# Graph transformer layer with edge softmax, linear attention and mixture of experts

A Trainium2 kernel in raw Bass, and a series of changes to it. Each change is traced through the code, then its result is given.

The kernel runs as a sequence of scopes: index tables, a node projection, an edge phase, a dense per-tile phase, expert routing, the expert layers and a final combine. In the edge phase the `STEPS` groups of 512 edges go through a software pipeline written with `walk`, which issues a head, a loop unrolled by `RING` = 8 and a tail that drains the lagging blocks. Gpsimd gathers rows into `gat`, the tensor engine transposes, expands and sums through PSUM, the scalar engine takes exponentials, and the vector engine takes the running maximum, which the scalar engine stores in `lst`, and rescales and adds into `acc`. Each engine has its own instruction stream, and counting semaphores such as `msg`, `agg` and `accum` order the writes and reads of the ring slots and PSUM banks.

## The inputs

The reference program's inputs, by name, type and shape:

~~~text
x: float32 [6250, 256]
src: int32 [206250]
dst: int32 [206250]
L0_gnn_W: float32 [256, 256]
L0_gnn_att_src: float32 [8, 32]
L0_gnn_att_dst: float32 [8, 32]
L0_gnn_bias: float32 [256]
L0_mix_Wqkv: float32 [768, 256]
L0_mix_ln1_g: float32 [256]
L0_mix_ln1_b: float32 [256]
L0_mix_W1: float32 [256, 256]
L0_mix_b1: float32 [256]
L0_mix_W2: float32 [256, 256]
L0_mix_b2: float32 [256]
L0_mix_ln2_g: float32 [256]
L0_mix_ln2_b: float32 [256]
L0_ffn_gate_w: float32 [256, 16]
L0_ffn_gate_b: float32 [16]
L0_ffn_w1: float32 [16, 256, 512]
L0_ffn_b1: float32 [16, 512]
L0_ffn_w2: float32 [16, 512, 256]
L0_ffn_b2: float32 [16, 256]
L0_ffn_gamma: float32 [256]
L0_ffn_beta: float32 [256]
~~~

## The kernel

This version passes the check below. Parts that the changes do not touch are left out, as marked.

~~~python
from contextlib import ExitStack
import concourse.bass as bass
from concourse import mybir
F32 = mybir.dt.float32
I32 = mybir.dt.int32
U32 = mybir.dt.uint32
ALU = mybir.AluOpType
ACT = mybir.ActivationFunctionType
AX = mybir.AxisListType
P = 128
N = 6250
D = 256
H = 8
C = D // H
CW = C + 1
ROW = H * CW
NT = -(-N // P)
NPAD = NT * P
E = 206250
J = 4
SE = J * P
STEPS = (E + NT * (SE - 1)) // SE
EPAD = E + SE
EC = -(-E // P)
PAD_DST = 1000000
X = 16
F = 512
XT = (2 * NPAD + X * (P - 1)) // P
NEG = -1.0e30
LN_EPS = 1e-5
RING = 8
CHUNK = 41
STEPS_PAD = -(-STEPS // CHUNK) * CHUNK
def walk(eng, count, lag, unroll, body, head=1):
    full = count // unroll - head
    for t in range(head * unroll):
        body(t, t % unroll, lambda l, t=t: 0 <= t - l < count)
    if full > 0:
        with eng.Fori(head, head + full) as u:
            for s in range(unroll):
                body(u * unroll + s, s, lambda l: True)
    for t in range((head + full) * unroll, count + lag):
        body(t, t % unroll, lambda l, t=t: 0 <= t - l < count)
def await_count(eng, sem, value, tick=None):
    if isinstance(value, int):
        if value > 0:
            eng.wait_ge(sem, value)
        return
    eng.wait_ge(sem, value)
    if tick is not None:
        eng.sem_inc(tick, 1)
def gps_kernel(nc, x, edges, gW, att_src, att_dst, gbias, wqkvT, ln1g, ln1b, w1T, b1, w2T, b2, ln2g, ln2b,
               gate_w, gate_b, ew1, eb1, ew2, eb2, gamma, beta, out):
    dram = lambda name, shape, dt=F32: nc.dram_tensor(name, shape, dt, kind="Internal").ap()
    table = dram("gather_table", (NPAD, ROW))
    xn_d = dram("xn_rows", (NPAD, D))
    x2_d = dram("x2_rows", (NPAD, D))
    slots_d = dram("slot_rows", (XT * P, D))
    eout_d = dram("expert_rows", (XT * P, D))
    with ExitStack() as whole:
        sb = lambda name, shape, dt=F32, ctx=whole: ctx.enter_context(nc.sbuf_tensor(name, shape, dt))
        sp_tick = whole.enter_context(nc.semaphore("sp_ticks"))
        dve_tick = whole.enter_context(nc.semaphore("dve_ticks"))
        ident = sb("ident", [P, P])
        mhalf = sb("mhalf", [P, 1])
        iota_n = sb("iota_n", [P, P])
        ones = sb("ones", [P, P])
        lower = sb("lower", [P, P])
        valid = sb("valid", [P, NT])
        adst = sb("adst", [P, NT, H])
        acc = sb("acc", [P, NT, ROW])
        kvb = sb("kvb", [P, 2, P + 4])
        top_v = sb("top_v", [P, NT, 2])
        top_i = sb("top_i", [P, NT, 2])
        slot = sb("slot", [P, NT, 2], I32)
        wtop = sb("wtop", [P, NT, 2])
        texp = sb("texp", [1, XT], I32)
        tile_f = sb("tile_f", [P, STEPS_PAD])
        tile_i = sb("tile_i", [1, STEPS_PAD], I32)
        start_i = sb("start_i", [1, STEPS_PAD], I32)
        with ExitStack() as ctx:
            s = lambda name, shape, dt=F32: sb("t_" + name, shape, dt, ctx)
            dst_i = s("dst_i", [P, EC], I32)
            dst_f = s("dst_f", [P, EC])
            less = s("less", [P, EC])
            part = s("part", [P, NT + 1])
            below = s("below", [P, NT + 1])
            cnt = s("cnt", [P, NT])
            cnt_i = s("cnt_i", [P, NT], I32)
            cumt = s("cumt", [P, NT])
            fst = s("fst", [P, NT])
            dfst = s("dfst", [P, NT])
            stepno_i = s("stepno_i", [P, STEPS_PAD], I32)
            stepno = s("stepno", [P, STEPS_PAD])
            mask = s("mask", [P, CHUNK, NT])
            nodetile = s("nodetile", [P, STEPS_PAD])
            offs = s("offs", [P, STEPS_PAD])
            iota_i = s("iota_i", [P, P], I32)
            ps = ctx.enter_context(nc.psum_tensor("t_ps", [P, 512], F32))
            loaded = ctx.enter_context(nc.semaphore("dst_loaded"))
            made = ctx.enter_context(nc.semaphore("constants_made"))
            summed = ctx.enter_context(nc.semaphore("counts_summed"))
            chain = ctx.enter_context(nc.semaphore("table_ops"))
# ... lines 104 to 108 left out
            def _(pool):
# ... lines 110 to 114 left out
                pool.iota(iota_i[:, :], [[1, P]], base=0, channel_multiplier=0).then_inc(made, 1)
                pool.iota(stepno_i[:, :], [[1, STEPS_PAD]], base=0, channel_multiplier=0).then_inc(made, 1)
                pool.wait_ge(made, 7)
                pool.affine_select(out=ident[:, :], in_=ident[:, :], compare_op=ALU.not_equal, fill=1.0,
# ... lines 119 to 124 left out
            def _(dve):
                done = [0]
                def link(ins):
                    done[0] += 1
                    ins.then_inc(chain, 1)
                    dve.wait_ge(chain, done[0])
                link(dve.memset(acc[:, :, :], 0.0))
                link(dve.memset(part[:, :], 0.0))
                dve.wait_ge(made, 10)
# ... lines 134 to 150 left out
                link(dve.tensor_tensor(dfst[:, 0:NT - 1], fst[:, 1:NT], fst[:, 0:NT - 1], ALU.subtract))
                for q in range(STEPS_PAD // CHUNK):
                    at = slice(q * CHUNK, (q + 1) * CHUNK)
                    m = mask[:, :, 0:NT - 1]
                    link(dve.tensor_tensor(m, stepno[:, at].unsqueeze(2).to_broadcast([P, CHUNK, NT - 1]),
                                           cumt[:, 0:NT - 1].unsqueeze(1).to_broadcast([P, CHUNK, NT - 1]),
                                           ALU.is_ge))
                    link(dve.tensor_reduce(nodetile[:, at], m, AX.X, ALU.add))
                    link(dve.tensor_tensor(m, m, dfst[:, 0:NT - 1].unsqueeze(1).to_broadcast([P, CHUNK, NT - 1]),
                                           ALU.mult))
                    link(dve.tensor_reduce(offs[:, at], m, AX.X, ALU.add))
                link(dve.tensor_scalar(tile_f[:, :], nodetile[:, :], float(P), None, ALU.mult))
                link(dve.tensor_copy(tile_i[:, :], nodetile[0:1, :]))
                link(dve.tensor_scalar(offs[:, :], offs[:, :], fst[:, 0:1], None, ALU.add))
                link(dve.scalar_tensor_tensor(offs[:, :], stepno[:, :], float(SE), offs[:, :], ALU.mult, ALU.add))
# ... lines 166 to 171 left out
        with ExitStack() as ctx:
            s = lambda name, shape, dt=F32: sb("n_" + name, shape, dt, ctx)
            gw_sb = s("gw", [P, 2, D])
            wg = s("wg", [P, 2, ROW + H])
            prod = s("prod", [P, 2, D])
            attb = s("attb", [P, 2, D])
# ... lines 178 to 184 left out
            rstd = s("rstd", [P, 2, 1])
            rows = s("rows", [P, 2, ROW])
            ek = s("ek", [P, 2, D])
            rk = s("rk", [P, 2, D])
# ... lines 189 to 191 left out
            pT = ctx.enter_context(nc.psum_tensor("n_pT", [P, 2, 512], F32))
            pG = ctx.enter_context(nc.psum_tensor("n_pG", [P, 512], F32))
            pK = ctx.enter_context(nc.psum_tensor("n_pK", [P, 2, 512], F32))
            pKV = ctx.enter_context(nc.psum_tensor("n_pKV", [P, 2, 512], F32))
            sem = lambda n: ctx.enter_context(nc.semaphore("n_" + n))
# ... lines 197 to 209 left out
                def body(t, k, on):
                    if on(0):
                        await_count(pool, norm, 4 * t + 3)
                        pool.tensor_tensor(rstd[:, k, :], ve[:, k, :], mhalf[:, :], ALU.pow).then_inc(rooted, 1)
# ... lines 214 to 220 left out
                def body(t, k, on):
                    if on(0):
                        await_count(sp, norm, 4 * (t - 2) + 4, sp_tick)
                        sp.dma_start(xt[:, k, :], x[bass.ds(t * P, P), :]).then_inc(x_in[k], 16)
                    if on(1):
                        k = (k - 1) % 2
                        await_count(sp, norm, 4 * (t - 1) + 4, sp_tick)
                        sp.dma_start(xn_d[bass.ds((t - 1) * P, P), :], xn[:, k, :]).then_inc(xn_out[k], 16)
                        await_count(sp, evac, 4 * (t - 1) + 1, sp_tick)
                        sp.dma_start(table[bass.ds((t - 1) * P, P), :], rows[:, k, :]).then_inc(row_out[k], 16)
# ... lines 231 to 253 left out
                def body(t, k, on):
                    if on(0):
                        await_count(dve, x_in[k], 8 * (t - k) + 16)
                        dve.bn_stats(st[:, k, :], xt[:, k, :]).then_inc(norm, 1)
                        await_count(dve, norm, 4 * t + 1, dve_tick)
                        dve.bn_aggr(mv[:, k, :], st[:, k, :]).then_inc(norm, 1)
                        await_count(dve, norm, 4 * t + 2)
                        dve.tensor_scalar(ve[:, k, :], mv[:, k, 1:2], LN_EPS, None, ALU.add).then_inc(norm, 1)
                        await_count(dve, rooted, t + 1)
                        await_count(dve, xn_out[k], 8 * (t - k - 2) + 16)
                        await_count(dve, tr, t - 1)
                        dve.tensor_scalar(xn[:, k, :], xt[:, k, :], mv[:, k, 0:1], rstd[:, k, :],
                                          ALU.subtract, ALU.mult).then_inc(norm, 1)
                    if on(1):
                        t, k = t - 1, (k - 1) % 2
                        await_count(dve, kact, 3 * t + 2)
                        await_count(dve, kvsum, t - 1)
                        dve.scalar_tensor_tensor(kf[:, k, :], ek[:, k, :], 1.0, rk[:, k, :], ALU.min,
                                                 ALU.add).then_inc(kdone, 1)
# ... lines 273 to 282 left out
            def _(pe):
# ... lines 284 to 287 left out
                def body(t, k, on):
# ... lines 289 to 305 left out
                    if on(1):
# ... lines 307 to 312 left out
                        last.then_inc(kvsum, 1)
                walk(pe, NT, 1, 2, body, head=2)
                for c in range(2):
                    pe.matmul(pKV[:, c, 0:P + 1], zero[:, 0:P], zero[:, :], start=False, stop=True,
                              skip_group_check=True).then_inc(kvsum, 1)
            @block.scalar
            def _(act):
                def body(t, k, on):
                    if not on(0):
                        return
                    await_count(act, tr, t + 1)
                    await_count(act, kproj, t - 1)
                    act.activation(xnT[:, k, :, :].rearrange("p c n -> p (c n)"), pT[:, k, 0:2 * P],
                                   ACT.Copy).then_inc(trc, 1)
                    await_count(act, proj, t + 1)
                    await_count(act, row_out[k], 8 * (t - k - 2) + 16)
                    act.activation(rows[:, k, :], pG[:, 0:ROW], ACT.Copy).then_inc(evac, 1)
                    act.activation(adst[:, bass.ds(t, 1), :], pG[:, ROW:ROW + H].unsqueeze(1), ACT.Copy).then_inc(evac, 1)
                    await_count(act, kproj, t + 1)
                    await_count(act, kdone, t - 1)
                    act.activation(ek[:, k, :], pK[:, k, 0:D], ACT.Exp).then_inc(kact, 1)
                    act.activation(rk[:, k, :], pK[:, k, 0:D], ACT.Relu).then_inc(kact, 1)
                    await_count(act, kvsum, t - 1)
                    act.activation(vv[:, k, :, 0:P], pK[:, k, D:2 * D].rearrange("p (c n) -> p c n", c=2),
                                   ACT.Copy).then_inc(kact, 1)
                    act.activation(vv[:, k, 0, P:P + 1], valid[:, bass.ds(t, 1)], ACT.Copy).then_inc(evac, 1)
                    act.activation(vv[:, k, 1, P:P + 1], valid[:, bass.ds(t, 1)], ACT.Copy).then_inc(evac, 1)
                walk(act, NT, 0, 2, body, head=2)
                act.wait_ge(evac, 4 * NT)
        with ExitStack() as ctx:
            s = lambda name, shape, dt=F32: sb("e_" + name, shape, dt, ctx)
            pair = s("pair", [P, RING, 2, J], I32)
            gat = [s(f"gat{k}", [P, J, ROW]) for k in range(RING)]
            dloc = s("dloc", [P, RING, J])
            hot = s("hot", [P, RING, J, P])
# ... lines 348 to 353 left out
            zb = s("zb", [P, RING, J, H + 1])
            big = s("big", [P, 1])
            pen = s("pen", [P, RING, J])
            mc4 = s("mc4", [P, RING, J, H])
            mc = s("mc", [P, RING, H])
# ... lines 359 to 361 left out
            dr = s("dr", [P, RING, H])
            rr = s("rr", [P, RING, H])
            ze = s("ze", [P, RING, J, H])
            le = s("le", [P, RING, J, H])
# ... lines 366 to 368 left out
            pX = ctx.enter_context(nc.psum_tensor("e_pX", [P, 2, 512], F32))
            pH = ctx.enter_context(nc.psum_tensor("e_pH", [P, 512], F32))
            pL = ctx.enter_context(nc.psum_tensor("e_pL", [P, 512], F32))
            pM = ctx.enter_context(nc.psum_tensor("e_pM", [P, 512], F32))
            pD = ctx.enter_context(nc.psum_tensor("e_pD", [P, 512], F32))
            pA = ctx.enter_context(nc.psum_tensor("e_pA", [P, 2, 512], F32))
            sem = lambda n: ctx.enter_context(nc.semaphore("e_" + n))
            pair_in = [sem(f"pair_in{k}") for k in range(RING)]
            rows_in = [sem(f"rows_in{k}") for k in range(RING)]
            init, absent, stated = sem("init"), sem("absent"), sem("maxima_stored")
            local, scan, upd, shift, msg, accum = (sem("one_hot"), sem("segment_max"), sem("max_updated"),
                                                   sem("shifted"), sem("messages"), sem("accumulated"))
            dscaled, rowcopy, lastcopy, factor, expd = (sem("dst_scaled"), sem("rows_copied"), sem("last_copied"),
                                                        sem("rescale_factor"), sem("exponentials"))
            turned, lastT, tomax, expand, agg = (sem("turned"), sem("last_turned"), sem("chunk_max"),
                                                 sem("expanded"), sem("aggregated"))
            ptick, etick, dtick = sem("pool_ticks"), sem("pe_ticks"), sem("dve_ticks")
            block = ctx.enter_context(nc.Block())
            UPD = 6
            @block.sync
            def _(sp):
                def body(t, k, on):
                    start = sp.value_load(start_i[0:1, bass.ds(t, 1)], min_val=0, max_val=E)
                    await_count(sp, local, 2 * (t - RING) + 1, sp_tick)
                    await_count(sp, rows_in[k], 8 * (t - k - RING) + 64, sp_tick)
                    sp.dma_start(pair[:, k, :, :],
                                 edges[:, bass.ds(start, SE)].rearrange("a (p j) -> p a j", p=P)).then_inc(pair_in[k], 16)
                walk(sp, STEPS, 0, RING, body)
            @block.gpsimd
            def _(pool):
                def body(t, k, on):
                    await_count(pool, pair_in[k], 2 * (t - k) + 16, ptick)
                    await_count(pool, agg, t - RING + 1, ptick)
                    for j in range(J):
                        pool.indirect_dma_start(gat[k][:, j, :], None, table,
                                                bass.IndirectOffsetOnAxis(pair[:, k, 0, j:j + 1], 0)
                                                ).then_inc(rows_in[k], 16)
                walk(pool, STEPS, 0, RING, body)
                for k in range(RING):
                    pool.wait_ge(rows_in[k], 64 * ((STEPS + RING - 1 - k) // RING))
            def heads(k):
                return gat[k][:, :, :].rearrange("p j (h c) -> p j h c", h=H)
            @block.vector
            def _(dve):
                dve.memset(diff[:, :, :], -1.0e25).then_inc(init, 1)
                dve.memset(zb[:, :, :, :], 1.0).then_inc(init, 1)
                dve.memset(lst[:, :, :], NEG).then_inc(init, 1)
                dve.memset(big[:, :], -NEG).then_inc(init, 1)
                dve.wait_ge(init, 4)
                at = lambda tab, i: tab[:, bass.ds(i, 1), :].rearrange("p a h -> p (a h)")
                pm = pM[:, 0:J * (H + 1)].rearrange("p (j h) -> p j h", j=J)
                pd = pD[:, 0:J * 2 * H].rearrange("p (j h) -> p j h", j=J)
                per_head = lambda ap: ap.rearrange("p (h c) -> p h c", h=H)
                def body(t, k, on):
                    t1, k1 = t - 1, (k - 1) % RING
                    t3, k3 = t - 3, (k - 3) % RING
                    t4, k4 = t - 4, (k - 4) % RING
                    t6, k6 = t - 6, (k - 6) % RING
                    if on(4):
                        await_count(dve, expand, t4 + 1)
                        dve.tensor_tensor(ze[:, k4, :, :], heads(k4)[:, :, :, C], pd[:, :, 0:H],
                                          ALU.add).then_inc(shift, 1)
                    if on(0):
                        await_count(dve, pair_in[k], 2 * (t - k) + 16)
                        await_count(dve, agg, t - RING + 1)
                        dve.tensor_scalar(dloc[:, k, :], pair[:, k, 1, :], tile_f[:, bass.ds(t, 1)], None,
                                          ALU.subtract).then_inc(local, 1)
                    if on(4):
                        await_count(dve, shift, 3 * t4 + 1)
                        dve.scalar_tensor_tensor(le[:, k4, :, :], ze[:, k4, :, :], 0.2, ze[:, k4, :, :], ALU.mult,
                                                 ALU.max).then_inc(shift, 1)
                    if on(3):
                        await_count(dve, absent, t3 + 1)
                        dve.tensor_tensor(mc4[:, k3, :, :], pm[:, :, 0:H],
                                          pen[:, k3, :].unsqueeze(2).to_broadcast([P, J, H]),
                                          ALU.subtract).then_inc(upd, 1)
                    if on(4):
# ... lines 446 to 452 left out
                    if on(0):
                        await_count(dve, local, 2 * t + 1)
                        dve.tensor_tensor(hot[:, k, :, :], iota_n[:, :].unsqueeze(1).to_broadcast([P, J, P]),
                                          dloc[:, k, :].unsqueeze(2).to_broadcast([P, J, P]),
                                          ALU.is_equal).then_inc(local, 1)
                    if on(3):
                        i3 = dve.value_load(tile_i[0:1, bass.ds(t3, 1)], min_val=0, max_val=NT - 1)
                        await_count(dve, upd, UPD * t3 + 2)
                        dve.tensor_tensor(uc[:, k3, :], mc[:, k3, :], at(adst, i3), ALU.add).then_inc(upd, 1)
                    if on(1):
                        await_count(dve, rowcopy, 2 * t1 + 1)
                        dve.tensor_tensor(diff[:, k1, 1:P], drow[:, k1, 0:P - 1], drow[:, k1, 1:P],
                                          ALU.subtract).then_inc(scan, 1)
                    if on(3):
                        await_count(dve, upd, UPD * t3 + 3)
                        dve.scalar_tensor_tensor(lc[:, k3, :], uc[:, k3, :], 0.2, uc[:, k3, :], ALU.mult,
                                                 ALU.max).then_inc(upd, 1)
                    if on(1):
                        await_count(dve, scan, 3 * t1 + 1)
                        dve.tensor_tensor_scan(smax[:, k1, :], diff[:, k1, 0:P], pX[0:J * H, k1 % 2, 0:P], 0.0,
                                               ALU.add, ALU.max).then_inc(scan, 1)
                    if on(3):
                        await_count(dve, upd, UPD * t3 + 4)
                        await_count(dve, stated, t3)
                        dve.tensor_tensor(dd[:, k3, H:2 * H], at(lst, i3), lc[:, k3, :], ALU.max).then_inc(upd, 1)
                    if on(6):
                        i6 = dve.value_load(tile_i[0:1, bass.ds(t6, 1)], min_val=0, max_val=NT - 1)
                        a = acc[:, bass.ds(i6, 1), :].rearrange("p a n -> p (a n)")
                        await_count(dve, factor, 2 * t6 + 2)
                        dve.tensor_tensor(per_head(a), per_head(a),
                                          rr[:, k6, :].unsqueeze(2).to_broadcast([P, H, CW]),
                                          ALU.mult).then_inc(accum, 1)
                    if on(3):
                        await_count(dve, upd, UPD * t3 + 5)
                        dve.tensor_tensor(dr[:, k3, :], at(lst, i3), dd[:, k3, H:2 * H],
                                          ALU.subtract).then_inc(upd, 1)
                    if on(1):
                        await_count(dve, scan, 3 * t1 + 2)
                        dve.scalar_tensor_tensor(lmax[:, k1, :], diff[:, k1, 1:P + 1], 0.0, smax[:, k1, :],
                                                 ALU.is_lt, ALU.mult).then_inc(scan, 1)
                    if on(4):
                        await_count(dve, expd, 2 * t4 + 2)
                        g = heads(k4)
                        dve.tensor_tensor(g[:, :, :, 0:C], g[:, :, :, 0:C],
                                          g[:, :, :, C:CW].to_broadcast([P, J, H, C]), ALU.mult).then_inc(msg, 1)
                    if on(6):
                        await_count(dve, accum, 2 * t6 + 1)
                        await_count(dve, agg, t6 + 1)
                        dve.tensor_tensor(a, a, pA[:, k6 % 2, 0:ROW], ALU.add).then_inc(accum, 1)
                        await_count(dve, accum, 2 * t6 + 2, dtick)
                walk(dve, STEPS, 6, RING, body)
            @block.scalar
            def _(act):
                def body(t, k, on):
                    t1, k1 = t - 1, (k - 1) % RING
                    t2, k2 = t - 2, (k - 2) % RING
                    t3, k3 = t - 3, (k - 3) % RING
                    t4, k4 = t - 4, (k - 4) % RING
                    if on(0):
                        await_count(act, local, 2 * t + 1)
                        act.activation(dsc[:, k, :, :], dloc[:, k, :].unsqueeze(2).to_broadcast([P, J, H]),
                                       ACT.Copy, scale=1.0e25).then_inc(dscaled, 1)
                    if on(3):
                        i3 = act.value_load(tile_i[0:1, bass.ds(t3, 1)], min_val=0, max_val=NT - 1)
                        act.activation(dd[:, k3, 0:H], adst[:, bass.ds(i3, 1), :].rearrange("p a h -> p (a h)"),
                                       ACT.Copy).then_inc(factor, 1)
                    if on(2):
                        await_count(act, tomax, t2 + 1)
                        act.activation(pen[:, k2, :], pM[:, 0:J * (H + 1)].rearrange("p (j h) -> p j h", j=J)[:, :, H],
                                       ACT.Relu, scale=NEG, bias=big[:, :]).then_inc(absent, 1)
                    if on(4):
                        await_count(act, shift, 3 * t4 + 3)
                        act.activation(sc[:, k4, :, :], se[:, k4, :, :], ACT.Relu, scale=-1.0).then_inc(expd, 1)
                        await_count(act, expd, 2 * t4 + 1)
                        act.activation(heads(k4)[:, :, :, C], sc[:, k4, :, :], ACT.Exp, scale=-1.0).then_inc(expd, 1)
                    if on(3):
                        await_count(act, upd, UPD * t3 + 6)
                        act.activation(rr[:, k3, :], dr[:, k3, :], ACT.Exp).then_inc(factor, 1)
                        act.activation(lst[:, bass.ds(i3, 1), :].rearrange("p a h -> p (a h)"), dd[:, k3, H:2 * H],
                                       ACT.Copy).then_inc(stated, 1)
                    if on(0):
                        await_count(act, turned, 2 * t + 1)
                        act.activation(drow[:, k, :], pX[0:J * H, k % 2, P:2 * P], ACT.Copy).then_inc(rowcopy, 1)
                        await_count(act, turned, 2 * t + 2)
                        act.activation(hotT[:, k, :, :].rearrange("p j n -> p (j n)"), pH[:, :],
                                       ACT.Copy).then_inc(rowcopy, 1)
                    if on(1):
                        await_count(act, lastT, t1 + 1)
                        act.activation(zb[:, k1, :, 0:H], pL[:, 0:J * H].rearrange("p (j h) -> p j h", j=J),
                                       ACT.Copy).then_inc(lastcopy, 1)
                walk(act, STEPS, 4, RING, body)
                act.wait_ge(expd, 2 * STEPS)
            @block.tensor
            def _(pe):
# ... lines 547 to 559 left out
                def turn_last(t, k):
                    await_count(pe, scan, 3 * t + 3, etick)
                    await_count(pe, lastcopy, t, etick)
                    pe.transpose(pL[:, 0:J * H], lmax[:, k, :], ident[0:J * H, 0:J * H]).then_inc(lastT, 1)
                def chunk_max(t, k):
                    await_count(pe, lastcopy, t + 1, etick)
                    await_count(pe, upd, UPD * (t - 1) + 1, etick)
                    for j in range(J):
                        o = j * (H + 1)
                        last = pe.matmul(pM[:, o:o + H + 1], hot[:, k, j, :], zb[:, k, j, :], start=True,
                                         stop=True)
                    last.then_inc(tomax, 1)
                def expand_nodes(t, k):
                    await_count(pe, factor, 2 * t + 1, etick)
                    await_count(pe, upd, UPD * t + 5, etick)
                    await_count(pe, rowcopy, 2 * t + 2, etick)
                    await_count(pe, shift, 3 * (t - 1) + 3, etick)
                    for j in range(J):
                        o = j * 2 * H
                        last = pe.matmul(pD[:, o:o + 2 * H], hotT[:, k, j, :], dd[:, k, :], start=True,
                                         stop=True)
                    last.then_inc(expand, 1)
                def aggregate(t, k):
                    await_count(pe, msg, t + 1, etick)
                    await_count(pe, accum, 2 * (t - 2) + 2, etick)
                    for j in range(J):
                        last = pe.matmul(pA[:, k % 2, 0:ROW], hot[:, k, j, :], gat[k][:, j, :], start=(j == 0),
                                         stop=(j == J - 1))
                    last.then_inc(agg, 1)
                def body(t, k, on):
                    if on(5):
                        aggregate(t - 5, (k - 5) % RING)
                    if on(2):
                        chunk_max(t - 2, (k - 2) % RING)
                    if on(0):
                        turn(t, k)
                    if on(1):
                        turn_last(t - 1, (k - 1) % RING)
                    if on(3):
                        expand_nodes(t - 3, (k - 3) % RING)
                walk(pe, STEPS, 5, RING, body)
        with ExitStack() as ctx:
            s = lambda name, shape, dt=F32: sb("m_" + name, shape, dt, ctx)
            wq = s("wq", [P, 2, D])
            w1 = s("w1", [P, 2, D])
            w2 = s("w2", [P, 2, D])
            wgate = s("wgate", [P, 2, X])
            b1c = s("b1c", [P, 2])
            VEC = {n: s(n, [P, D]) for n in ("ln1g", "ln1b", "ln2g", "ln2b", "b2", "gbias")}
            gateb = s("gateb", [P, X])
            xt = s("xt", [P, 2, D])
            xn = s("xn", [P, 2, D])
            xnT = s("xnT", [P, 2, 2, P])
            eq = s("eq", [P, 2, 2, P])
            rq = s("rq", [P, 2, 2, P])
            qf = s("qf", [P, 2, 2, P])
            den = s("den", [P, 2, H])
            zi = s("zi", [P, 2, H])
            tt = s("tt", [P, 2, D])
# ... lines 619 to 638 left out
            ps = ctx.enter_context(nc.psum_tensor("m_ps", [P, 8, 512], F32))
            pX_, pQ, pT, p1, pH, pYY, p3, pL = (ps[:, b, :] for b in range(8))
            sem = lambda n: ctx.enter_context(nc.semaphore("m_" + n))
# ... lines 642 to 648 left out
            NV, NP_, NA = 34, 8, 7
            @block.gpsimd
            def _(pool):
                def body(t, k, on):
                    for at in (9, 21, 27):
                        await_count(pool, vec, NV * t + at)
                        pool.tensor_tensor(rstd[:, k, :], ve[:, k, :], mhalf[:, :], ALU.pow).then_inc(rooted, 1)
                walk(pool, NT, 0, 2, body)
            @block.sync
            def _(sp):
                for dst, src in ((wq, wqkvT[:, 0:D]), (w1, w1T), (w2, w2T), (wgate, gate_w)):
                    sp.dma_start(dst[:, :, :], src.rearrange("(k p) n -> p k n", p=P)).then_inc(w_in, 16)
                with nc.allow_non_contiguous_dma(reason="a bias of 256 floats, once"):
                    sp.dma_start(b1c[:, :], b1.rearrange("(k p) -> p k", p=P)).then_inc(w_in, 16)
                for n, v in (("ln1g", ln1g), ("ln1b", ln1b), ("ln2g", ln2g), ("ln2b", ln2b), ("b2", b2),
# ... lines 664 to 667 left out
                sp.dma_start(slots_d.rearrange("(t p) n -> p t n", p=P),
                             zeros[:, :].unsqueeze(1).to_broadcast([P, XT, D])).then_inc(slots_zero, 16)
                def body(t, k, on):
                    if on(0):
                        await_count(sp, vec, NV * (t - 2) + NV, sp_tick)
                        sp.dma_start(xt[:, k, :], x[bass.ds(t * P, P), :]).then_inc(x_in[k], 16)
                        sp.dma_start(xn[:, k, :], xn_d[bass.ds(t * P, P), :]).then_inc(x_in[k], 16)
                    if on(1):
                        t, k = t - 1, (k - 1) % 2
                        await_count(sp, vec, NV * t + 24, sp_tick)
                        sp.dma_start(x2_d[bass.ds(t * P, P), :], x2[:, k, :]).then_inc(x2_out[k], 16)
                walk(sp, NT, 1, 2, body)
                for k in range(2):
                    sp.wait_ge(x2_out[k], 16 * ((NT + 1 - k) // 2))
                sp.wait_ge(slots_zero, 16)
            @block.vector
            def _(dve):
                dve.memset(zeros[:, :], 0.0).then_inc(zeroed, 1)
                dve.wait_ge(w_in, 16 * 12)
                def body(t, k, on):
# ... lines 688 to 703 left out
                    for c in range(2):
                        link(dve.tensor_tensor(tt[:, k, P * c:P * c + P].rearrange("p (h c) -> p h c", h=4),
                                               pt[:, c, 0:P].rearrange("p (h c) -> p h c", h=4),
                                               zi[:, k, 4 * c:4 * c + 4].unsqueeze(2).to_broadcast([P, 4, C]),
                                               ALU.mult))
                    link(dve.tensor_tensor(x1p[:, k, :], tt[:, k, :], xn[:, k, :], ALU.add))
# ... lines 710 to 719 left out
                    affine(x1[:, k, :], x1p[:, k, :], VEC["ln1g"], VEC["ln1b"])
                    a = acc[:, bass.ds(t, 1), :].rearrange("p a n -> p (a n)")
                    ah = hd(a)
                    link(dve.tensor_scalar(gden[:, k, :], ah[:, :, C], 1e-16, None, ALU.add))
                    link(dve.reciprocal(zi[:, k, :], gden[:, k, :]))
                    link(dve.tensor_tensor(hd(gnn[:, k, :]), ah[:, :, 0:C],
                                           zi[:, k, :].unsqueeze(2).to_broadcast([P, H, C]), ALU.mult))
                    link(dve.tensor_tensor(gnn[:, k, :], gnn[:, k, :], VEC["gbias"][:, :], ALU.add))
                    link(dve.scalar_tensor_tensor(nb[:, k, :], gnn[:, k, :], 0.0, xt[:, k, :], ALU.max, ALU.add))
# ... lines 729 to 795 left out
            def _(act):
                act.wait_ge(w_in, 16 * 12)
                def body(t, k, on):
                    if not on(0):
                        return
                    both = lambda ap: ap[:, k, :, :].rearrange("p c n -> p (c n)")
                    await_count(act, pes, NP_ * t + 1)
                    act.activation(both(xnT), pX_[:, 0:D], ACT.Copy).then_inc(acts, 1)
                    await_count(act, pes, NP_ * t + 2)
                    act.activation(both(eq), pQ[:, 0:D], ACT.Exp).then_inc(acts, 1)
                    act.activation(both(rq), pQ[:, 0:D], ACT.Relu).then_inc(acts, 1)
                    await_count(act, pes, NP_ * t + 4)
                    act.activation(both(x1T), p1[:, 0:D], ACT.Copy).then_inc(acts, 1)
                    await_count(act, pes, NP_ * t + 5)
                    for c in range(2):
                        act.activation(hT[:, k, c, :], pH[:, P * c:P * c + P], ACT.Gelu, bias=b1c[:, c:c + 1]).then_inc(acts, 1)
                    await_count(act, pes, NP_ * t + 7)
                    act.activation(both(x3T), p3[:, 0:D], ACT.Copy).then_inc(acts, 1)
                walk(act, NT, 0, 2, body)
                act.wait_ge(acts, NA * NT)
        with ExitStack() as ctx:
# ... lines 817 to 833 left out
            R = 4
            stage = [s(f"stage{k}", [P, D]) for k in range(R)]
            sidx = [s(f"sidx{k}", [P, 2], I32) for k in range(R)]
            pr = ctx.enter_context(nc.psum_tensor("r_pr", [P, 4, 512], F32))
            sem = lambda n: ctx.enter_context(nc.semaphore("r_" + n))
# ... lines 839 to 843 left out
            HALF = 25 * X
            @block.vector
            def _(dve):
# ... lines 847 to 886 left out
                def body(t, k, on):
                    await_count(dve, scattered[k], (t - k - R) * (32 // R) + 32, dtick)
                    dve.tensor_copy(sidx[k][:, :], slot[:, bass.ds(t, 1), :].rearrange("p a n -> p (a n)")
                                    ).then_inc(idx_staged, 1)
# ... lines 891 to 903 left out
                def body(t, k, on):
                    await_count(act, scattered[k], (t - k - R) * (32 // R) + 32, atick)
                    act.activation(stage[k][:, :], acc[:, bass.ds(t, 1), 0:D].rearrange("p a n -> p (a n)"),
                                   ACT.Copy).then_inc(rows_staged, 1)
# ... lines 908 to 910 left out
                def body(t, k, on):
                    await_count(pool, rows_staged, t + 1, tick)
                    await_count(pool, idx_staged, t + 1, tick)
                    for c in range(2):
                        pool.indirect_dma_start(slots_d, bass.IndirectOffsetOnAxis(sidx[k][:, c:c + 1], 0),
                                                stage[k][:, :], None).then_inc(scattered[k], 16)
# ... lines 917 to 919 left out
        with ExitStack() as ctx:
            s = lambda name, shape, dt=F32: sb("x_" + name, shape, dt, ctx)
            R = 4
# ... lines 923 to 930 left out
            pT = ctx.enter_context(nc.psum_tensor("x_pT", [P, 2, 512], F32))
            pH = ctx.enter_context(nc.psum_tensor("x_pH", [P, 2, 512], F32))
            pY = ctx.enter_context(nc.psum_tensor("x_pY", [P, 2, 512], F32))
            sem = lambda n: ctx.enter_context(nc.semaphore("x_" + n))
# ... lines 935 to 941 left out
            UN = R
# ... lines 943 to 947 left out
                def body(t, k, on):
                    e = sp.value_load(texp[0:1, bass.ds(t, 1)], min_val=0, max_val=X - 1)
                    await_count(sp, prod, t - R + 1, sp_tick)
                    sp.dma_start(xs[:, k, :], slots_d[bass.ds(t * P, P), :]).then_inc(in_[k], 16)
                    sp.dma_start(w1e[:, k, :, :], ew1[bass.ds(e, 1), :, :].rearrange("a (k p) f -> p (a k) f", p=P)
                                 ).then_inc(in_[k], 16)
                    sp.dma_start(w2e[:, k, :, :], ew2[bass.ds(e, 1), :, :].rearrange("a (k p) f -> p (a k) f", p=P)
                                 ).then_inc(in_[k], 16)
# ... lines 956 to 986 left out
            def _(act):
                act.wait_ge(b_in, 32)
                def body(t, k, on):
                    if on(0):
                        await_count(act, turned, t + 1)
                        await_count(act, hid, t - R + 1)
                        act.activation(xsT[:, k % R, :, :].rearrange("p c n -> p (c n)"), pT[:, k % 2, 0:D],
                                       ACT.Copy).then_inc(tcopied, 1)
                    if on(1):
                        t1, q, b = t - 1, (k - 1) % R, (k - 1) % 2
                        e = act.value_load(texp[0:1, bass.ds(t1, 1)], min_val=0, max_val=X - 1)
                        await_count(act, prod, t1 - R + 2, atick2)
                        await_count(act, hid, t1 + 1, atick2)
                        for o in range(4):
                            act.activation(hT[:, q, o, :], pH[:, b, P * o:P * o + P], ACT.Relu,
                                           bias=b1a[:, bass.ds(e * 4 + o, 1)]).then_inc(relu, 1)
                walk(act, XT, 1, UN, body)
            @block.vector
            def _(dve):
                dve.wait_ge(b_in, 32)
                def body(t, k, on):
                    if on(0):
                        e = dve.value_load(texp[0:1, bass.ds(t, 1)], min_val=0, max_val=X - 1)
                        await_count(dve, out_[k], 4 * (t - k))
                        await_count(dve, prod, t + 1)
                        dve.tensor_tensor(ye[:, k % R, :], pY[:, k % 2, 0:D],
                                          b2a[:, bass.ds(e, 1), :].rearrange("p a n -> p (a n)"), ALU.add
                                          ).then_inc(summed, 1)
# ... lines 1015 to 1017 left out
                def body(t, k, on):
                    await_count(pool, summed, t + 1, ptick)
                    pool.dma_start(eout_d[bass.ds(t * P, P), :], ye[:, k % R, :]).then_inc(out_[k % R], 16)
# ... lines 1021 to 1023 left out
        with ExitStack() as ctx:
            s = lambda name, shape, dt=F32: sb("c_" + name, shape, dt, ctx)
            R = 4
# ... lines 1027 to 1038 left out
            sem = lambda n: ctx.enter_context(nc.semaphore("c_" + n))
# ... lines 1040 to 1046 left out
            NV = 8
# ... lines 1048 to 1051 left out
                def body(t, k, on):
                    if on(0):
                        await_count(sp, vec, NV * (t - R) + NV, sp_tick)
                        sp.dma_start(x2[:, k, :], x2_d[bass.ds(t * P, P), :]).then_inc(x2_in[k], 16)
                    if on(2):
                        q = (k - 2) % R
                        await_count(sp, vec, NV * (t - 2) + NV, sp_tick)
                        sp.dma_start(out[bass.ds((t - 2) * P, P), :], o[:, q, :]).then_inc(out_[q], 16)
# ... lines 1060 to 1064 left out
                def body(t, k, on):
                    await_count(act, eo_in[k], 8 * (t - k), atick)
                    act.activation(sidx[k][:, :], slot[:, bass.ds(t, 1), :].rearrange("p a n -> p (a n)"),
                                   ACT.Copy).then_inc(staged, 1)
# ... lines 1069 to 1071 left out
                def body(t, k, on):
                    if on(0):
                        await_count(pool, staged, t + 1, ptick)
                        await_count(pool, vec, NV * (t - R) + NV, ptick)
                        for c in range(2):
                            pool.indirect_dma_start(eo[k][:, c, :], None, eout_d,
                                                    bass.IndirectOffsetOnAxis(sidx[k][:, c:c + 1], 0)
                                                    ).then_inc(eo_in[k], 16)
                    if on(2):
                        await_count(pool, vec, NV * (t - 2) + 5)
                        pool.tensor_tensor(rstd[:, (k - 2) % R, :], ve[:, (k - 2) % R, :], mhalf[:, :],
                                           ALU.pow).then_inc(rooted, 1)
# ... lines 1084 to 1112 left out
_OUTS = [((NPAD, D), 'float32')]
def kernel(**inputs):
# ... lines 1115 to 1137 left out
    for name, a in ins.items():
        a = c(a)
        arrays[f"in_{name}_dram"] = a
        args.append(nc.dram_tensor(f"in_{name}_dram", a.shape, _mybir.dt.from_np(a.dtype), kind="ExternalInput").ap())
    for i, (shape, dtype) in enumerate(_OUTS):
        dt = _mybir.dt.from_np(_np.dtype(dtype))
        args.append(nc.dram_tensor(f"out_{i}_dram", shape, dt, kind="ExternalOutput").ap())
# ... lines 1145 to 1148 left out
~~~

## The check

Each version is built for the chip and then run in the instruction-level simulator with its race detector on. The run must end, and the outputs must be finite and agree with the reference within bounds. A version can fail by a data race (a PSUM bank conflict among them), a semaphore race, a deadlock, NaN or inf, wrong values, a read of memory that it has not written, or a refusal by the build. The simulator fills memory that was never written with NaN and refuses most reads of bytes that still belong to an earlier tile.

## Change 1, to the kernel above

~~~diff
--- before.py
+++ after.py
@@ -587,8 +587,8 @@
                                          stop=(j == J - 1))
                     last.then_inc(agg, 1)
                 def body(t, k, on):
-                    if on(5):
-                        aggregate(t - 5, (k - 5) % RING)
+                    if on(6):
+                        aggregate(t - 6, (k - 6) % RING)
                     if on(2):
                         chunk_max(t - 2, (k - 2) % RING)
                     if on(0):
@@ -597,7 +597,7 @@
                         turn_last(t - 1, (k - 1) % RING)
                     if on(3):
                         expand_nodes(t - 3, (k - 3) % RING)
-                walk(pe, STEPS, 5, RING, body)
+                walk(pe, STEPS, 6, RING, body)
         with ExitStack() as ctx:
             s = lambda name, shape, dt=F32: sb("m_" + name, shape, dt, ctx)
             wq = s("wq", [P, 2, D])
~~~

The change has the tensor engine run `aggregate` six steps behind the current one instead of five, and extends its `walk` lag from 5 to 6. Two things are to be checked: whether each `agg` wait in the vector and gpsimd bodies can be met without a cycle through `msg` and `accum`, and whether `hot` and `gat` slots stay intact until the later `aggregate` has read them.

In iteration t the tensor engine now opens with `aggregate` for step t - 6. It asks for `msg` >= t - 5 and `accum` >= 2(t - 8) + 2, both raised in vector iteration t - 2. Vector iteration t needs that matmul twice: through `await_count(dve, agg, t6 + 1)`, and through `expd`, because the scalar `Exp` stands behind `tomax` and `chunk_max` stands behind `aggregate`. `chunk_max` also asks for `upd` from the `mc4` line of vector iteration t, which precedes the multiply. No circle closes. The tail of `walk` runs t = 448 to 456, so step 450 is included and `agg` reaches 451.

Slot k is refilled for step t. The gathers and `dloc` both wait for `agg` >= t - 7, the end of `aggregate` for step t - 8 in tensor iteration t - 2, and the write of `hot[:, k, :, :]` follows `dloc` in the vector stream. The Trainium skill's TensorE page says that matmuls complete in program order, so this count also covers the earlier reads of `hot` by `chunk_max`. Both buffers are overwritten only after their last read.

Verdict: it passes the check.

Result: the version passed the check.

## Change 2, on top of change 1

~~~diff
--- before.py
+++ after.py
@@ -597,7 +597,7 @@
                         turn_last(t - 1, (k - 1) % RING)
                     if on(3):
                         expand_nodes(t - 3, (k - 3) % RING)
-                walk(pe, STEPS, 6, RING, body)
+                walk(pe, STEPS, 5, RING, body)
         with ExitStack() as ctx:
             s = lambda name, shape, dt=F32: sb("m_" + name, shape, dt, ctx)
             wq = s("wq", [P, 2, D])
~~~

The change lowers the lag of the tensor engine's `walk` from 6 to 5, while `body` still calls `aggregate` under `on(6)`. Two things are to be checked: whether `walk` still reaches every t at which a guard in the tensor engine's `body` holds, and whether `agg` reaches the count that the vector engine's last `await_count(dve, agg, t6 + 1)` asks for.

`STEPS` is (206250 + 49 * 511) // 512 = 451. With an unroll of 8 the head runs t = 0 to 7, `full` is 55, the loop runs t = 8 to 447, and the tail `range((head + full) * unroll, count + lag)` now runs t = 448 to 455. The guards `on(0)` to `on(3)` hold for the last time at t = 450 to 453, all reached. `on(6)` holds while t - 6 < 451, so its last t is 456, one past the end of the tail. `aggregate` for step 450 is never issued.

Each `aggregate` adds one to `agg` through `last.then_inc(agg, 1)`. Steps 0 to 449 give 450. Gpsimd and `dloc` ask for at most 450 - 7 = 443, which is met. The vector engine walks with lag 6, so it reaches t = 456 with `t6` = 450 and asks for `agg` >= 451.

The tensor engine has finished its `walk` and nothing else raises `agg`. The vector engine stays parked before the add into `a`, and the run cannot end.

Verdict: it deadlocks.

Result: the version deadlocked.

~~~text
DeadlockException: Deadlock detected!
simulate(): machine quiescent with 6 timeline(s) still parked — deadlock:
  The program has branches, so an instruction said to be still to come may never run.
  Core 0: DVE is stuck at I-3322 (TensorTensor, kernel.py:501): e_aggregated (Sem161) is 450 and must be >= 451. Everything found on this core that adds to it has run; PE I-5198 (Matmult, kernel.py:586) is the last in program order.
  Core 0: PE is stuck at I-5207 (EventSemaphore, just before kernel.py:759): barrier_Pool_Activation_PE_DVE_SP_release (Sem97) is 0 and must be >= 1. PL I-5214 (EventSemaphore, just before kernel.py:655) would add 4, but comes 1 instruction after I-5213, where PL is stuck; 4 more instructions would add to it.
[cut]
~~~

## Change 3, to the kernel above

~~~diff
--- before.py
+++ after.py
@@ -423,7 +423,7 @@
                     t1, k1 = t - 1, (k - 1) % RING
                     t3, k3 = t - 3, (k - 3) % RING
                     t4, k4 = t - 4, (k - 4) % RING
-                    t6, k6 = t - 6, (k - 6) % RING
+                    t7, k7 = t - 7, (k - 7) % RING
                     if on(4):
                         await_count(dve, expand, t4 + 1)
                         dve.tensor_tensor(ze[:, k4, :, :], heads(k4)[:, :, :, C], pd[:, :, 0:H],
@@ -475,12 +475,12 @@
                         await_count(dve, upd, UPD * t3 + 4)
                         await_count(dve, stated, t3)
                         dve.tensor_tensor(dd[:, k3, H:2 * H], at(lst, i3), lc[:, k3, :], ALU.max).then_inc(upd, 1)
-                    if on(6):
-                        i6 = dve.value_load(tile_i[0:1, bass.ds(t6, 1)], min_val=0, max_val=NT - 1)
-                        a = acc[:, bass.ds(i6, 1), :].rearrange("p a n -> p (a n)")
-                        await_count(dve, factor, 2 * t6 + 2)
+                    if on(7):
+                        i7 = dve.value_load(tile_i[0:1, bass.ds(t7, 1)], min_val=0, max_val=NT - 1)
+                        a = acc[:, bass.ds(i7, 1), :].rearrange("p a n -> p (a n)")
+                        await_count(dve, factor, 2 * t7 + 2)
                         dve.tensor_tensor(per_head(a), per_head(a),
-                                          rr[:, k6, :].unsqueeze(2).to_broadcast([P, H, CW]),
+                                          rr[:, k7, :].unsqueeze(2).to_broadcast([P, H, CW]),
                                           ALU.mult).then_inc(accum, 1)
                     if on(3):
                         await_count(dve, upd, UPD * t3 + 5)
@@ -495,12 +495,12 @@
                         g = heads(k4)
                         dve.tensor_tensor(g[:, :, :, 0:C], g[:, :, :, 0:C],
                                           g[:, :, :, C:CW].to_broadcast([P, J, H, C]), ALU.mult).then_inc(msg, 1)
-                    if on(6):
-                        await_count(dve, accum, 2 * t6 + 1)
-                        await_count(dve, agg, t6 + 1)
-                        dve.tensor_tensor(a, a, pA[:, k6 % 2, 0:ROW], ALU.add).then_inc(accum, 1)
-                        await_count(dve, accum, 2 * t6 + 2, dtick)
-                walk(dve, STEPS, 6, RING, body)
+                    if on(7):
+                        await_count(dve, accum, 2 * t7 + 1)
+                        await_count(dve, agg, t7 + 1)
+                        dve.tensor_tensor(a, a, pA[:, k7 % 2, 0:ROW], ALU.add).then_inc(accum, 1)
+                        await_count(dve, accum, 2 * t7 + 2, dtick)
+                walk(dve, STEPS, 7, RING, body)
             @block.scalar
             def _(act):
                 def body(t, k, on):
@@ -516,15 +516,15 @@
                         i3 = act.value_load(tile_i[0:1, bass.ds(t3, 1)], min_val=0, max_val=NT - 1)
                         act.activation(dd[:, k3, 0:H], adst[:, bass.ds(i3, 1), :].rearrange("p a h -> p (a h)"),
                                        ACT.Copy).then_inc(factor, 1)
-                    if on(2):
-                        await_count(act, tomax, t2 + 1)
-                        act.activation(pen[:, k2, :], pM[:, 0:J * (H + 1)].rearrange("p (j h) -> p j h", j=J)[:, :, H],
-                                       ACT.Relu, scale=NEG, bias=big[:, :]).then_inc(absent, 1)
                     if on(4):
                         await_count(act, shift, 3 * t4 + 3)
                         act.activation(sc[:, k4, :, :], se[:, k4, :, :], ACT.Relu, scale=-1.0).then_inc(expd, 1)
                         await_count(act, expd, 2 * t4 + 1)
                         act.activation(heads(k4)[:, :, :, C], sc[:, k4, :, :], ACT.Exp, scale=-1.0).then_inc(expd, 1)
+                    if on(2):
+                        await_count(act, tomax, t2 + 1)
+                        act.activation(pen[:, k2, :], pM[:, 0:J * (H + 1)].rearrange("p (j h) -> p j h", j=J)[:, :, H],
+                                       ACT.Relu, scale=NEG, bias=big[:, :]).then_inc(absent, 1)
                     if on(3):
                         await_count(act, upd, UPD * t3 + 6)
                         act.activation(rr[:, k3, :], dr[:, k3, :], ACT.Exp).then_inc(factor, 1)
@@ -597,7 +597,7 @@
                         turn_last(t - 1, (k - 1) % RING)
                     if on(3):
                         expand_nodes(t - 3, (k - 3) % RING)
-                walk(pe, STEPS, 5, RING, body)
+                walk(pe, STEPS, 6, RING, body)
         with ExitStack() as ctx:
             s = lambda name, shape, dt=F32: sb("m_" + name, shape, dt, ctx)
             wq = s("wq", [P, 2, D])
~~~

The change moves the vector engine's `acc` update from six to seven steps behind, puts the scalar engine's `pen` block after its `on(4)` block, and lengthens two `walk` lags. Two things are to be checked: whether the waits on `accum`, `tomax`, `expd` and `absent` form no cycle across the three engines, and whether `rr` and `pA` slots keep their contents until the later update reads them.

Tensor iteration t opens with `aggregate` for step t - 5, which asks for `accum` >= 2(t - 7) + 2. The add of step t - 7 raises that, now at the end of vector iteration t. `chunk_max` for step t - 2 stands behind it, and the scalar `pen` line waits for its `tomax`. Before that add, vector iteration t multiplies step t - 4 after `expd` >= 2(t - 4) + 2; the `Exp` behind it now precedes `pen` and waits for `shift`, not `tomax`. `mc4` needs `absent` >= t - 2, from scalar iteration t - 1 and the `chunk_max` of tensor iteration t - 1. The add's `agg` >= t - 6 comes from tensor iteration t - 2. No circle closes.

Slot `rr` of step s is refilled after `upd` >= 6(s + 8) + 6, raised in vector iteration s + 11. The vector engine reads it in iteration s + 7, which ends with `await_count(dve, accum, 2 * t7 + 2, dtick)`. The bank of `pA` is rewritten by step s + 2, which waits for `accum` >= 2s + 2, the add of step s. Both keep their contents.

Verdict: it passes the check.

Result: the version passed the check.

## Change 4, on top of change 3

~~~diff
--- before.py
+++ after.py
@@ -587,8 +587,8 @@
                                          stop=(j == J - 1))
                     last.then_inc(agg, 1)
                 def body(t, k, on):
-                    if on(5):
-                        aggregate(t - 5, (k - 5) % RING)
+                    if on(6):
+                        aggregate(t - 6, (k - 6) % RING)
                     if on(2):
                         chunk_max(t - 2, (k - 2) % RING)
                     if on(0):
~~~

The change makes the tensor engine call `aggregate` under `on(6)` for step t - 6 instead of under `on(5)` for step t - 5. Two things are to be checked: whether the tensor engine's `walk` lag covers the last `aggregate`, and whether every wait on `agg`, for the `acc` update and for reuse of `gat` and `hot`, can be met without a cycle.

The version it starts from already has `walk(pe, STEPS, 6, RING, body)`. With `STEPS` = 451 its tail runs t = 448 to 456. `on(6)` holds while t - 6 < 451, so its last t is 456, for step 450. `aggregate` is issued for steps 0 to 450 and `agg` ends at 451, the count that the last `await_count(dve, agg, t7 + 1)` asks for at t = 457.

For the `acc` update, vector iteration t asks for `agg` >= t - 6, the sum of step t - 7 at the head of tensor iteration t - 1. That `aggregate` needs `msg` >= t - 6, raised in vector iteration t - 3, and `accum` >= 2(t - 9) + 2, raised at the end of vector iteration t - 2. Both lie behind the waiter.

For slot reuse, the gathers and `dloc` of step t ask for `agg` >= t - 7, the sum of step t - 8 in tensor iteration t - 2. It needs `accum` >= 2(t - 10) + 2, from vector iteration t - 3, and `msg` from iteration t - 4. Each wait points to earlier iterations, so no circle closes.

Verdict: it passes the check.

Result: the version passed the check.

## Change 5, on top of change 4

~~~diff
--- before.py
+++ after.py
@@ -597,7 +597,7 @@
                         turn_last(t - 1, (k - 1) % RING)
                     if on(3):
                         expand_nodes(t - 3, (k - 3) % RING)
-                walk(pe, STEPS, 6, RING, body)
+                walk(pe, STEPS, 5, RING, body)
         with ExitStack() as ctx:
             s = lambda name, shape, dt=F32: sb("m_" + name, shape, dt, ctx)
             wq = s("wq", [P, 2, D])
~~~

The change sets the lag of the tensor engine's `walk` to 5 instead of 6, leaving `aggregate` under `on(6)` and the vector engine's lag at 7. Two things are to be checked: whether the `agg` increments over the whole run equal the count awaited by the last `on(7)` block, and whether the tail of `walk` runs every block of the tensor engine's `body` for the final step.

Each call of `aggregate` raises `agg` once, through `last.then_inc(agg, 1)`, and the call stands under `on(6)`. With `STEPS` = 451 the head and the loop of `walk` cover t = 0 to 447, and lag 5 ends the tail at t = 455. There `aggregate` handles step 449, so the whole run raises `agg` 450 times. The vector engine walks with lag 7 and reaches t = 457, where `t7` = 450 and `await_count(dve, agg, t7 + 1)` asks for 451. One increment is missing.

For the final step 450, `turn` runs at t = 450, `turn_last` at 451, `chunk_max` at 452 and `expand_nodes` at 453, all inside the tail. Its `aggregate` belongs to t = 456, which `range((head + full) * unroll, count + lag)` leaves out.

The inputs of that sum become ready: `msg` reaches 451 in vector iteration 454, and `accum` reaches 2 * 448 + 2 = 898 in iteration 455. The tensor engine has left its `walk` and no other line raises `agg`, so the vector engine waits forever before the add into `a`.

Verdict: it deadlocks.

Result: the version deadlocked.

~~~text
DeadlockException: Deadlock detected!
simulate(): machine quiescent with 6 timeline(s) still parked — deadlock:
  The program has branches, so an instruction said to be still to come may never run.
  Core 0: DVE is stuck at I-3332 (TensorTensor, kernel.py:501): e_aggregated (Sem161) is 450 and must be >= 451. Everything found on this core that adds to it has run; PE I-5208 (Matmult, kernel.py:586) is the last in program order.
  Core 0: PL is stuck at I-5223 (EventSemaphore, just before kernel.py:655): barrier_Pool_Activation_PE_DVE_SP_gather (Sem96) is 3 and must be >= 4. DVE I-5218 (Drain, just before kernel.py:685) would add 1, but comes 2 instructions after I-3332, where DVE is stuck; 16 more instructions would add to it.
[cut]
~~~
